# A change to a kernel

A Trainium2 kernel in raw Bass. Each change is traced through the code before it is run; then its result is given, and at the end why.

## The inputs

From the reference program:

~~~python
kernel_name = 'mk_decoder_postln_d1_seqx_r8_7aa371'
~~~

The reference program's inputs, by name, type and shape:

~~~text
x: float32 [2, 256, 256]
ctx_512: float32 [2, 512, 64]
L0_attn_Wq_down: float32 [64, 256]
L0_attn_bq_down: float32 [64]
L0_attn_Wkv_down: float32 [64, 256]
L0_attn_bkv_down: float32 [64]
L0_attn_Wq_up: float32 [128, 64]
L0_attn_bq_up: float32 [128]
L0_attn_Wk_up: float32 [128, 64]
L0_attn_bk_up: float32 [128]
L0_attn_Wv_up: float32 [256, 64]
L0_attn_bv_up: float32 [256]
L0_attn_Wo: float32 [256, 256]
L0_attn_bo: float32 [256]
L0_xattn_Wq: float32 [2048, 256]
L0_xattn_w_kc_q: float32 [16, 128, 192]
L0_xattn_w_kc_kv: float32 [16, 128, 64]
L0_xattn_W_qr: float32 [16, 192, 64]
L0_xattn_W_kr: float32 [16, 64, 64]
L0_xattn_Wo: float32 [256, 2048]
L0_ffn_gate: float32 [8, 256]
L0_ffn_expert_bias: float32 [8]
L0_ffn_w1: float32 [8, 128, 256]
L0_ffn_w2: float32 [8, 256, 128]
L0_ffn_w3: float32 [8, 128, 256]
L0_ffn_shared_w1: float32 [128, 256]
L0_ffn_shared_w2: float32 [256, 128]
L0_ffn_shared_w3: float32 [128, 256]
~~~

## The kernel

This version passes the check below. Parts that the changes do not touch are left out, as marked.

~~~python
from contextlib import ExitStack
import concourse.bass as bass
from concourse import mybir
F32 = mybir.dt.float32
F32R = mybir.dt.float32r
BF16 = mybir.dt.bfloat16
ACT = mybir.ActivationFunctionType
ALU = mybir.AluOpType
AX = mybir.AxisListType
P = 128
D = 256
T = 512
NT = T // P
SEQ = 256
NH = 16
HD = 16
NQUAD = NH // 4
NPAIR = NH // 2
LK = 512
DC = 64
NKC = LK // P
NE = 8
EPS = 1e-5
KROWS = 3 * HD
NUNIT = 2 * NPAIR
NGRP = 2 * NQUAD
ALAG = 2
LAG = 2
NQ = 2 * LAG + 1
def decoder_layer(nc, x, ctx, Wq_down, bq_down, Wkv_down, bkv_down, Wq_up, bq_up, Wk_up, bk_up, Wv_up,
                  bv_up, Wo, bo, xWq, w_kc_q, w_kc_kv, W_qr, W_kr, xWo, gate, expert_bias, w1, w2, w3,
                  sw1, sw2, sw3, rope_c, rope_s, kv_c, kv_s, out):
    stack = ExitStack()
    with stack:
        def sb(name, shape, dt=F32, scope=stack):
            return scope.enter_context(nc.sbuf_tensor(name, shape, dt))
        def sem(name):
            return stack.enter_context(nc.semaphore(name))
        cx = ExitStack()
# ... lines 40 to 51 left out
        ident = sb("ident", [P, P])
        identb = sb("identb", [P, P], BF16)
        ones64 = sb("ones64", [P, DC])
        eps_col = sb("eps_col", [P, 1])
        mhalf = sb("mhalf", [P, 1])
        own_rows = sb("own_rows", [4, 2])
        x_nat = sb("x_nat", [P, NT, D])
        x1 = sb("x1", [P, NT, D])
        x1T = sb("x1T", [P, 2, T])
# ... lines 61 to 64 left out
        KA = sb("KA", [P, 2 * LK], F32R)
        KB = sb("KB", [DC + 4, 2 * LK], F32R)
# ... lines 67 to 77 left out
        CT = sb("CT", [P, NQUAD, T], scope=early)
        CN = sb("CN", [P, NQUAD, T], scope=early)
# ... lines 80 to 105 left out
        QS = sb("QS", [P, NPAIR, T], F32R, scope=early)
        KS = sb("KS", [P, NPAIR, T], F32R, scope=early)
# ... lines 108 to 123 left out
        w2T = sb("w2T", [P, NE, D], BF16, scope=late)
        QA = sb("QA", [P, NQ, 2, SEQ], F32R, scope=late)
        QB = sb("QB", [DC + 4, NQ, 2, SEQ], F32R, scope=late)
# ... lines 127 to 131 left out
        w1n = sb("w1n", [P, NE, D], BF16, scope=late)
        w3n = sb("w3n", [P, NE, D], BF16, scope=late)
        w2n = sb("w2n", [P, 2, NE, P], BF16, scope=late)
        w13T = sb("w13T", [P, NE, 2, 2, P], BF16, scope=late)
# ... lines 136 to 142 left out
        before = sb("before", [P, NE, NE], scope=late)
# ... lines 144 to 147 left out
        ps = stack.enter_context(nc.psum_tensor("ps", [P, 8, 512], F32))
# ... lines 149 to 196 left out
        exp_sb = sem("exp_sb")
# ... lines 198 to 218 left out
        r_sb = [sem(f"r_sb{k}") for k in range(3)]
# ... lines 220 to 225 left out
        nT_sb = [sem(f"nT_sb{k}") for k in range(2)]
# ... lines 227 to 245 left out
        ew_ps = sem("ew_ps")
        ew_sb = sem("ew_sb")
        shw_ps = sem("shw_ps")
        shw_sb = sem("shw_sb")
# ... lines 250 to 261 left out
        scratch = nc.dram_tensor("head_scratch", [2, 2, NPAIR, 2 * HD, T], F32, kind="Internal").ap()
# ... lines 263 to 266 left out
        def _(sp):
            sp.dma_start(x_nat[:], x_rows).then_inc(ld_x, 16)
            sp.dma_start(wd_nat[0:DC, :], Wkv_down).then_inc(ld_down, 16)
            sp.dma_start(wd_nat[DC:P, :], Wq_down).then_inc(ld_down, 16)
# ... lines 271 to 294 left out
            def weights(g):
                hs = slice(4 * g, 4 * g + 4)
                sp.dma_start(wq[:, hs, :], xWq.rearrange("(h k) i -> k h i", k=P)[:, hs, :]).then_inc(ld_wg[g], 16)
                sp.dma_start(wcq[:, hs, :], w_kc_q.rearrange("h k q -> k h q")[:, hs, :]).then_inc(ld_wg[g], 16)
                sp.dma_start(wckv[:, hs, :], w_kc_kv.rearrange("h k d -> k h d")[:, hs, :]).then_inc(ld_wg[g], 16)
                sp.dma_start(wo[:, :, 512 * g:512 * g + 512], wo_view[:, :, 512 * g:512 * g + 512]).then_inc(ld_wg[g], 16)
            weights(0)
            def heads_out(half):
                for kq in range(2):
                    sp.wait_ge(hi_sb, 2 * half + kq + 1)
                    sp.dma_start(scratch[half, kq, :, 0:HD, :], dhi[:, kq, half, :].bitcast(F32)).then_inc(scratch_w[half], 16)
                    sp.wait_ge(lo_sb, 2 * half + kq + 1)
                    sp.dma_start(scratch[half, kq, :, HD:, :], dlo[:, kq, half, :].bitcast(F32)).then_inc(scratch_w[half], 16)
            def heads_in(half):
                sp.wait_ge(scratch_w[half], 64)
                if half == 0:
                    sp.wait_ge(ones_ready, 1)
                    sp.wait_ge(kv_rot, 10)
                for par in range(2):
                    k_rows, q_rows = (scratch[half, kq].rearrange("(p two) r t -> two r p t", two=2)[par] for kq in range(2))
                    r0, slots = 64 * par, slice(4 * half, 4 * half + 4)
                    for dst, src in [(KS[r0:r0 + HD], k_rows[0:HD]), (KS[r0 + HD:r0 + KROWS], k_rows),
                                     (QS[r0:r0 + 2 * HD], q_rows), (QS[r0 + 2 * HD:r0 + KROWS], q_rows[0:HD])]:
                        sp.dma_start(dst[:, slots, :].bitcast(F32), src).then_inc(stack_ld[half], 16)
            heads_out(0)
            heads_out(1)
# ... lines 321 to 334 left out
            sp.wait_ge(U_out, NPAIR)
            sp.wait_ge(exp_sb, 4 * NGRP)
            sp.dma_start(sw13n[:, 0, :], sw1).then_inc(ld_sh, 16)
            sp.dma_start(sw13n[:, 1, :], sw3).then_inc(ld_sh, 16)
# ... lines 339 to 342 left out
            for t in range(NT):
                sp.wait_ge(norm_sb[2], t + 1)
                sp.dma_start(out_rows[:, t, :], y[:, t, :]).then_inc(stored, 16)
            sp.wait_ge(stored, 16 * NT)
        @block.gpsimd
        def _(pool):
# ... lines 349 to 377 left out
            g.affine_select(out=sel[:].rearrange("p (g r) -> p g r", g=4), in_=sel[:].rearrange("p (g r) -> p g r", g=4),
                            pattern=[[-32, 4], [0, 32]], compare_op=ALU.not_equal, fill=1.0,
                            base=-HD, channel_multiplier=1).then_inc(consts, 1)
            g.tensor_copy(identb[:], ident[:]).then_inc(consts, 1)
            pool.wait_ge(ld_kv, 48)
            for b in range(2):
                bs = slice(NKC * b, NKC * b + NKC)
                H = DC // 2
# ... lines 386 to 394 left out
            for t in range(NT):
                g.tensor_tensor(x_nat[:, t, :], x_nat[:, t, :], bo_row[:], ALU.add).then_inc(xbo, 1)
            def reciprocal_root(k, t):
                pool.wait_ge(mv_sb[k], t + 1)
                g.tensor_tensor(rstd[:, k, t, 0:1], mv[:, k, t, 1:2], eps_col[:], ALU.add).then_inc(ve_sb[k], 1)
                pool.wait_ge(ve_sb[k], t + 1)
                g.tensor_tensor(rstd[:, k, t, 1:2], rstd[:, k, t, 0:1], mhalf[:], ALU.pow).then_inc(rstd_sb[k], 1)
            pool.wait_ge(consts, 8)
            for t in range(2):
                reciprocal_root(0, t)
            pool.wait_ge(exp_sb, 4 * NGRP)
            pool.wait_ge(M_out, NPAIR)
            pool.wait_ge(U_out, NPAIR)
            pool.dma_start(w1n[:], w1.rearrange("e h i -> h e i")).then_inc(ld_moe, 16)
            pool.dma_start(w3n[:], w3.rearrange("e h i -> h e i")).then_inc(ld_moe, 16)
            for c in range(2):
                pool.dma_start(w2n[:, c, :, :], w2[:, c * P:(c + 1) * P, :].rearrange("e p h -> p e h")).then_inc(ld_moe, 16)
            g.memset(before[:], 1.0).then_inc(const2, 1)
            pool.wait_ge(const2, 1)
            g.affine_select(out=before[:], in_=before[:], pattern=[[1, NE], [-1, NE]], compare_op=ALU.is_gt, fill=0.0,
                            base=0, channel_multiplier=0).then_inc(const2, 1)
            for n in range(NUNIT + LAG - 1):
                m = n - LAG
                if m >= 0:
                    s = m % 2
                    pool.wait_ge(xexp_sb, NKC * m + 2)
                    if m >= 2:
                        pool.wait_ge(xsum_done, m - 1)
                    g.tensor_tensor(psums[:, s, :], probs[:, s, 0, :], probs[:, s, 1, :], ALU.add).then_inc(xadd_sb, 1)
                    for kc in range(2, NKC):
                        pool.wait_ge(xexp_sb, NKC * m + kc + 1)
                        pool.wait_ge(xadd_sb, 3 * m + kc - 1)
                        g.tensor_tensor(psums[:, s, :], psums[:, s, :], probs[:, s, kc, :], ALU.add).then_inc(xadd_sb, 1)
                if n == 2:
                    reciprocal_root(0, 2)
                if n == 3:
                    reciprocal_root(0, 3)
                if n == NPAIR + LAG + 2:
                    reciprocal_root(1, 0)
                if n == NPAIR + LAG + 3:
                    reciprocal_root(1, 1)
            reciprocal_root(1, 2)
            reciprocal_root(1, 3)
            for t in range(NT):
                reciprocal_root(2, t)
        STEPS = 5
        PRE = 8
        @block.tensor
        def _(pe):
            def bank(k):
                return ps[:, k, :]
            pe.wait_ge(consts, 2)
            pe.wait_ge(ld_x, 16)
            for c in range(2):
                for t in range(NT):
                    mm = pe.transpose(ps[:, c, t * P:(t + 1) * P], x_nat[:, t, c * P:(c + 1) * P], ident[:])
                mm.then_inc(xT_ps, 1)
            pe.wait_ge(ld_down, 32)
# ... lines 453 to 490 left out
            def attn_max(i, j):
                b, g = i // NQUAD, i % NQUAD
                t, hp = 2 * b + j // 2, j % 2
                n = 4 * i + j
                if n == 0:
                    pe.wait_ge(kvT_sb, 2)
                    pe.wait_ge(kvT_lo, 1)
                if j == 0 and i < NQUAD and g % 2 == 0:
                    pe.wait_ge(stack_ld[g // 2], 8 * 16)
                if n >= 2:
                    pe.wait_ge(max_sb, n - 1)
                for k in range(2):
                    h = 4 * g + hp + 2 * k
                    r0 = 64 * (h % 2)
                    mm = pe.matmul(ps[:, n % 2, k * SEQ:(k + 1) * SEQ], QS[r0:r0 + KROWS, h // 2, t * P:(t + 1) * P],
                                   KS[r0:r0 + KROWS, h // 2, b * SEQ:(b + 1) * SEQ], start=True, stop=True)
                mm.then_inc(max_ps, 1)
            def attn_maxT(i):
                pe.wait_ge(msplit_sb, i + 1)
                pe.wait_ge(WoT_out, sum(1 for k in range(min(PRE + 4 * i + 6, STEPS * NPAIR)) if k % STEPS == 1))
                for u in range(2):
                    mm = pe.transpose(ps[0:8, 7, u * P:(u + 1) * P],
                                      msplit[:, i % 2, u, :, :].rearrange("p h s -> p (h s)"), ident[:])
                mm.then_inc(mT_ps, 1)
            def attn_exp(i, j):
                b, g = i // NQUAD, i % NQUAD
                h = 4 * g + j
                n = 4 * i + j
                r0 = 64 * (h % 2)
                if j == 0:
                    pe.wait_ge(m_ld[i], 64)
                if n >= 2:
                    pe.wait_ge(exp_sb, n - 1)
                for kc in range(2):
                    mm = pe.matmul(ps[:, 2 + n % 2, kc * SEQ:(kc + 1) * SEQ],
                                   KS[r0:r0 + KROWS + 2, h // 2, b * SEQ + kc * P:b * SEQ + (kc + 1) * P],
                                   QS[r0:r0 + KROWS + 2, h // 2, b * SEQ:(b + 1) * SEQ], start=True, stop=True)
                mm.then_inc(exp_ps, 1)
            def attn_pv(i):
                b, g = i // NQUAD, i % NQUAD
                pe.wait_ge(exp_sb, 4 * i + 4)
                if i >= 1:
                    pe.wait_ge(rcp_sb, i)
                for kc in range(2):
                    for hh in range(4):
                        mm = pe.matmul(ps[32 * hh:32 * hh + 32, 4, 0:SEQ], V1[:, 2 * b + kc, 4 * g + hh, :],
                                       probs[:, i % 2, hh, kc * SEQ:(kc + 1) * SEQ], start=(kc == 0), stop=(kc == 1),
                                       tile_position=(0, 32 * hh))
                mm.then_inc(pv_done, 1)
            def attn_sum(i):
                b, g = i // NQUAD, i % NQUAD
                if i == 0:
                    pe.wait_ge(consts, 8)
                pe.wait_ge(ct_sb, i + 1)
                pe.matmul(ps[:, 4, SEQ:2 * SEQ], sel[:], CT[:, g, b * SEQ:(b + 1) * SEQ], start=True, stop=True).then_inc(sum_ps, 1)
            def attn_proj(t, o, gs):
                pe.wait_ge(cn_sb, NQUAD * (t // 2 + 1))
                for g in gs:
                    mm = pe.matmul(o, CN[:, g, t * P:(t + 1) * P], WoPT[:, g, :], start=(g == 0), stop=(g == NQUAD - 1))
                if NQUAD - 1 in gs:
                    mm.then_inc(proj_ps[0], 1)
            def normed_T(k, src, t, bank_no):
                pe.wait_ge(norm_sb[k], t + 1)
                for c in range(2):
                    mm = pe.transpose(ps[:, bank_no, c * P:(c + 1) * P], src[:, t, c * P:(c + 1) * P], ident[:])
                mm.then_inc(nT_ps[k], 1)
# ... lines 557 to 572 left out
            def step_WoT(p):
                if p >= 1:
                    pe.wait_ge(WoT_out, p)
                if STEPS * p + 1 - PRE >= 6:
                    pe.wait_ge(mT_sb, min(NGRP, (STEPS * p - 1 - PRE) // 4))
                for k in range(2):
                    for c in range(2):
                        mm = pe.transpose(ps[:, 7, k * D + c * P:k * D + (c + 1) * P],
                                          wo[:, c, (2 * p + k) * P:(2 * p + k + 1) * P], ident[:])
                mm.then_inc(WoT_ps, 1)
            def step_D(p):
                if p == 0:
                    pe.wait_ge(ld_wqr, 48)
                pe.wait_ge(C_out, p + 1)
                for k in range(2):
                    o = ps[DC * k:DC * k + DC, 6, D:2 * D]
                    pe.matmul(o, wqr0[:, 2 * p + k, :], C_sb[:, k, :], start=True, stop=False)
                    mm = pe.matmul(o, wqr1[DC * k:DC * k + DC, p, :], C_sb[DC * k:DC * k + DC, 2, :], start=False, stop=True)
                mm.then_inc(D_ps, 1)
            def step_U(p):
                pe.wait_ge(WoT_out, p + 1)
                for k in range(2):
                    mm = pe.matmul(ps[DC * k:DC * k + DC, 5, 0:D], wckv[:, 2 * p + k, :], WoT_sb[:, k, :],
                                   start=True, stop=True)
                mm.then_inc(U_ps, 1)
            def step_M(p):
                pe.wait_ge(D_out, p + 1)
                pe.wait_ge(U_out, p + 1)
                for c in range(2):
                    mm = pe.matmul(ps[:, 5, D + c * P:D + (c + 1) * P], D_sb[:, c * P:(c + 1) * P], wkrT[:, p, :],
                                   start=True, stop=True)
                mm.then_inc(M_ps, 1)
            steps = [step_C, step_WoT, step_D, step_U, step_M]
            for k in range(PRE):
                steps[k % STEPS](k // STEPS)
            pe.wait_ge(kv_rot, 10)
            pe.wait_ge(half_sb, 1)
            pe.wait_ge(rot_tmp, 2)
            for j in range(2 * NKC):
                mm = pe.transpose(ps[:, j // NKC, (j % NKC) * P:(j % NKC + 1) * P],
                                  kv_dup[:, j, :, :].rearrange("p s d -> p (s d)"), ident[:])
            mm.then_inc(kvT_ps, 1)
            for i in range(NGRP + ALAG):
                for j in range(4):
                    if i < NGRP:
                        attn_max(i, j)
                    if i >= ALAG:
                        attn_exp(i - ALAG, j)
                    if i >= ALAG + 1 and j == 0:
                        attn_pv(i - ALAG - 1)
                    if i >= ALAG + 1 and j == 2:
                        attn_sum(i - ALAG - 1)
                    if i == NGRP and j < 2:
                        if j == 0:
                            pe.wait_ge(max_sb, 4 * NGRP)
                        attn_proj(j, ps[:, j, 0:D], range(NQUAD))
                    if i == NGRP + 1 and 1 <= j < 3:
                        normed_T(0, x1, j - 1, j - 1)
                    k = PRE + 4 * i + j
                    if k < STEPS * NPAIR:
                        steps[k % STEPS](k // STEPS)
                    if 1 <= i <= NGRP and j == 1:
                        attn_maxT(i - 1)
            def query(n):
                b, p = n // NPAIR, n % NPAIR
                if n == 0:
                    pe.wait_ge(nT_sb[0], 2)
                    pe.wait_ge(D_out, NPAIR)
                    pe.wait_ge(M_out, NPAIR)
                if n == NPAIR:
                    pe.wait_ge(nT_sb[0], 4)
                if n >= 1:
                    pe.wait_ge(qlo_sb, 2 * n)
# ... lines 646 to 650 left out
            def xmax(n, r):
                b = n // NPAIR
                hh, qt = r // 2, r % 2
                u = 4 * n + r
                s = n % NQ
                if r == 0:
                    pe.wait_ge(qhi_sb, 4 * n + 4)
                    pe.wait_ge(qlo_sb, 2 * n + 2)
                if u >= 2:
                    pe.wait_ge(xmax_sb, u - 1)
                q = slice(qt * P, qt * P + P)
                o = bank(u % 2)
                pe.matmul(o, QA[:, s, hh, q], KA[:, b * LK:(b + 1) * LK], start=True, stop=False)
                pe.matmul(o, QB[0:DC, s, hh, q], KB[0:DC, b * LK:(b + 1) * LK],
                          start=False, stop=True).then_inc(xmax_ps, 1)
            def xmaxT(n):
                pe.wait_ge(xmsplit_sb, n + 1)
                pe.wait_ge(qlo_sb, 2 * min(NUNIT, n + 3))
                for qt in range(2):
                    mm = pe.transpose(ps[0:4, 6, qt * P:(qt + 1) * P],
                                      xmsplit[:, n % 4, qt, :, :].rearrange("p h s -> p (h s)"), ident[:])
                mm.then_inc(xmT_ps, 1)
            def xexp(n, kc):
                b = n // NPAIR
                u = NKC * n + kc
                s = n % NQ
                if kc == 0:
                    pe.wait_ge(xm_sb, 2 * n + 2)
                if u >= 2:
                    pe.wait_ge(xexp_sb, u - 1)
                k0 = b * LK + kc * P
                o = bank(2 + u % 2)
                pe.matmul(o, KA[:, k0:k0 + P], QA[:, s, :, :], start=True, stop=False)
                pe.matmul(o, KB[:, k0:k0 + P], QB[:, s, :, :], start=False, stop=True).then_inc(xexp_ps, 1)
            def xsum(n):
                if n == NUNIT - 1:
                    pe.wait_ge(xlast_sb, NKC - 1)
                else:
                    pe.wait_ge(xadd_sb, 3 * n + 3)
                for hh in range(2):
                    mm = pe.matmul(ps[DC * hh:DC * hh + DC, 4 + n % 2, SEQ:2 * SEQ], ones64[:],
                                   psums[:, n % 2, hh * SEQ:(hh + 1) * SEQ], start=True, stop=True)
                mm.then_inc(xsum_done, 1)
            def xpv(n, kc):
                b = n // NPAIR
                pe.wait_ge(xexp_sb, NKC * n + kc + 1)
                if kc == 0 and n >= 2:
                    pe.wait_ge(ctxn_sb, n - 1)
                for hh in range(2):
                    mm = pe.matmul(ps[DC * hh:DC * hh + DC, 4 + n % 2, 0:SEQ], kv_dup[:, NKC * b + kc, 0, :],
                                   probs[:, n % 2, kc, hh * SEQ:(hh + 1) * SEQ], start=(kc == 0), stop=(kc == NKC - 1))
                if kc == NKC - 1:
                    mm.then_inc(xpv_done, 1)
            def expert_weights(m):
                e = m // 2
                if m == 0:
                    pe.wait_ge(r_sb[0], NT)
                    pe.wait_ge(ld_moe, 64)
                if m in (1, 3):
                    pe.wait_ge(nT_sb[0], 3 + m // 2)
                if m >= 1:
                    pe.wait_ge(ew_sb, m)
                if m >= 8 and m % 2 == 0:
                    pe.wait_ge(shw_sb, m // 2 - 3)
                o = ps[:, 7, 0:SEQ].bitcast(BF16)
                if m % 2 == 0:
                    for w, src in enumerate([w1n, w3n]):
                        for c in range(2):
                            k = 2 * w + c
                            mm = pe.transpose(o[:, k * P:(k + 1) * P], src[:, e, c * P:(c + 1) * P], identb[:])
                else:
                    for c in range(2):
                        mm = pe.transpose(o[:, c * P:(c + 1) * P], w2n[:, c, e, :], identb[:])
                mm.then_inc(ew_ps, 1)
            def shared_weights(r):
                if r == 0:
                    pe.wait_ge(ld_sh, 80)
                pe.wait_ge(ew_sb, NE + 2 * r)
                for c in range(2):
                    if r < 2:
                        mm = pe.transpose(ps[:, 7, c * P:(c + 1) * P], sw13n[:, r, c * P:(c + 1) * P], ident[:])
                    elif r == 2:
                        mm = pe.transpose(ps[:, 7, c * P:(c + 1) * P], sw2n[:, c, :], ident[:])
                    else:
                        mm = pe.transpose(ps[:, 7, c * NE:(c + 1) * NE], gate_n[:, c * P:(c + 1) * P], ident[0:NE, 0:NE])
                mm.then_inc(shw_ps, 1)
            def out_proj(t, p):
                o = ps[:, 7, 0:SEQ] if t < 2 else ps[:, t - 2, 0:SEQ]
                pe.wait_ge(ctxn_sb, NPAIR * (t // 2) + p + 1)
                if t == 0 and p == 0:
                    pe.wait_ge(ew_sb, 2 * NE)
                if t == 1 and p == 0:
                    pe.wait_ge(r_sb[1], 1)
                if t >= 2 and p == 0:
                    pe.wait_ge(xmax_sb, 4 * NUNIT)
                mm = pe.matmul(o, ctxn[:, p, t * P:(t + 1) * P], U_sb[:, p, :], start=(p == 0), stop=(p == NPAIR - 1))
                if p == NPAIR - 1:
                    mm.then_inc(proj_ps[1], 1)
            def gate_scores(b, o):
                pe.wait_ge(nT_sb[1], 2 * b + 2)
                for u in range(2):
                    t = 2 * b + u
                    for c in range(2):
                        mm = pe.matmul(o[:, u * NE:(u + 1) * NE], x2T[:, c, t * P:(t + 1) * P], gateT[:, c, :],
                                       start=(c == 0), stop=(c == 1))
                mm.then_inc(gate_ps, 1)
# ... lines 757 to 786 left out
            def down(q):
# ... lines 788 to 791 left out
                for u in range(2):
                    o = ps[:, 2 + b, u * D:(u + 1) * D]
                    if e < 0:
                        mm = pe.matmul(o, hsh[:, b, u * P:(u + 1) * P], sw2T[:], start=(u == 0), stop=False,
                                       skip_group_check=True)
                    else:
                        mm = pe.matmul(o, hid[:, q % 2, u * P:(u + 1) * P], w2T[:, e, :], start=False,
                                       stop=(e == NE - 1), skip_group_check=True)
                mm.then_inc(down_done, 1)
            query(0)
            query(1)
            for n in range(NUNIT + LAG + 1):
                for r in range(4):
                    if n < NUNIT:
                        xmax(n, r)
                    if n >= LAG + 1:
                        xpv(n - LAG - 1, r)
                    if LAG <= n < NUNIT + LAG:
                        xexp(n - LAG, r)
                    if n == 0 and r == 0:
                        attn_pv(NGRP - 1)
                    if n == 0 and r == 2:
                        attn_sum(NGRP - 1)
                    if n in (1, 2) and r >= 2:
                        if n == 1 and r == 2:
                            pe.wait_ge(mT_sb, NGRP)
                            pe.wait_ge(WoT_out, NPAIR)
                        if n == 2 and r == 2:
                            pe.wait_ge(r_sb[0], 3)
                        attn_proj(1 + n, ps[:, 7, 0:D], (2 * (r - 2), 2 * (r - 2) + 1))
                    if n in (3, 4) and r == 2:
                        pe.wait_ge(ew_sb, 2 * n - 5)
                        normed_T(0, x1, n - 1, 7)
                    if 3 <= n < 3 + NE and r % 2 == 1:
                        expert_weights(2 * (n - 3) + r // 2)
                    if NE - 1 <= n < NE + 3 and r == 0:
                        shared_weights(n - NE + 1)
                    if n == NE + 3:
                        out_proj(0, 2 * r)
                        out_proj(0, 2 * r + 1)
                    if n == NE + 4 and r >= 1:
                        for p in range(3 * (r - 1), min(3 * r, NPAIR)):
                            out_proj(1, p)
                    if n == NE + 5 and r == 3:
                        normed_T(1, x2, 0, 7)
                    if n == NE + 6 and r == 1:
                        pe.wait_ge(nT_sb[1], 1)
                        normed_T(1, x2, 1, 7)
                    if n == NE + 6 and r == 3:
                        gate_scores(0, ps[:, 7, 0:SEQ])
# ... lines 842 to 892 left out
        def _(act):
            a = nc.scalar
            act.wait_ge(xT_ps, 1)
            a.activation(xT[:, 0, :], ps[:, 0, :], ACT.Copy).then_inc(xT_act, 1)
            act.wait_ge(wu_ps, 1)
            a.activation(WuT[:], ps[:, 3, 0:P], ACT.Copy).then_inc(wu_sb, 1)
            a.activation(WvT[:], ps[0:DC, 3, P:3 * P], ACT.Copy).then_inc(wu_sb, 1)
            act.wait_ge(lat_ps, 1)
            act.wait_ge(ld_bias, 8 * 16)
            a.activation(lat[:], ps[:, 6, :], ACT.Identity, bias=bias_d[:, 0:1]).then_inc(lat_sb, 1)
            for kq in range(2):
# ... lines 904 to 906 left out
                act.wait_ge(half_sb, kq + 1)
                a.activation(dhi[:, kq, 0, :], dense[:, kq, 0, :], ACT.Copy).then_inc(hi_sb, 1)
            for kq in range(2):
                act.wait_ge(rot_sb, kq + 1)
                a.activation(dhi[:, kq, 1, :], dense[:, kq, 1, :], ACT.Copy).then_inc(hi_sb, 1)
            act.wait_ge(wkr_ps, 1)
            a.activation(wkrT[:].rearrange("p a b -> p (a b)"), ps[:, 6:8, :].rearrange("p a b -> p (a b)"),
                         ACT.Copy).then_inc(wkr_sb, 1)
            def attn_exp(i, j):
                n = 4 * i + j
                act.wait_ge(exp_ps, n + 1)
                if j == 0 and i >= 2:
                    act.wait_ge(pv_done, i - 1)
                a.activation(probs[:, i % 2, j, :], ps[:, 2 + n % 2, :], ACT.Exp, scale=0.25).then_inc(exp_sb, 1)
            def step_C(p):
                act.wait_ge(C_ps, p + 1)
                if p >= 1:
                    act.wait_ge(D_ps, p)
                a.activation(C_sb[:].rearrange("p a b -> p (a b)"),
                             ps[:, 5:7, :].rearrange("p a b -> p (a b)")[:, 0:3 * D], ACT.Copy).then_inc(C_out, 1)
            def step_WoT(p):
                act.wait_ge(WoT_ps, p + 1)
                if p >= 1:
                    act.wait_ge(U_ps, p)
                a.activation(WoT_sb[:].rearrange("p a b -> p (a b)"), ps[:, 7, :], ACT.Copy).then_inc(WoT_out, 1)
            def step_D(p):
                act.wait_ge(D_ps, p + 1)
                if p >= 1:
                    act.wait_ge(M_ps, p)
                a.activation(D_sb[:], ps[:, 6, D:2 * D], ACT.Copy).then_inc(D_out, 1)
            def step_U(p):
                act.wait_ge(U_ps, p + 1)
                a.activation(U_sb[:, p, :], ps[:, 5, 0:D], ACT.Copy).then_inc(U_out, 1)
            def step_M(p):
                act.wait_ge(M_ps, p + 1)
                a.activation(M_sb[:, :, p, :], ps[:, 5, D:2 * D].rearrange("p (c m) -> p c m", c=2), ACT.Copy).then_inc(M_out, 1)
            steps = [step_C, step_WoT, step_D, step_U, step_M]
            def attn_ct(i):
                b, g = i // NQUAD, i % NQUAD
                act.wait_ge(pv_done, i + 1)
                a.activation(CT[:, g, b * SEQ:(b + 1) * SEQ], ps[:, 4, 0:SEQ], ACT.Copy).then_inc(ct_sb, 1)
            def normed_T(k, dst, t, bank_no):
                act.wait_ge(nT_ps[k], t + 1)
                a.activation(dst[:, :, t * P:(t + 1) * P], ps[:, bank_no, 0:D].rearrange("p (c q) -> p c q", c=2),
                             ACT.Copy).then_inc(nT_sb[k], 1)
            for k in range(PRE):
                steps[k % STEPS](k // STEPS)
            act.wait_ge(kvT_ps, 1)
            a.activation(KA[:], ps[:, 0:2, :].rearrange("p a b -> p (a b)"), ACT.Copy).then_inc(kvT_sb, 1)
            act.wait_ge(ones_ready, 2)
            act.wait_ge(kvT_sb, 1)
            a.activation(KB[0:DC, :], KA[0:DC, :].bitcast(F32), ACT.Copy).then_inc(kvT_sb, 1)
            for i in range(NGRP + ALAG):
                for j in range(4):
                    if i >= ALAG:
                        attn_exp(i - ALAG, j)
                    if i >= ALAG + 1 and j == 0:
                        attn_ct(i - ALAG - 1)
                    if i == NGRP + 1 and 1 <= j < 3:
                        normed_T(0, x1T, j - 1, j - 1)
                    k = PRE + 4 * i + j
                    if k < STEPS * NPAIR:
                        steps[k % STEPS](k // STEPS)
                    if 1 <= i <= NGRP and j == 1:
                        act.wait_ge(mT_ps, i)
                        if i >= 3:
                            act.wait_ge(m_ld[i - 3], 64)
                        a.activation(mT[:, (i - 1) % 2, :], ps[0:8, 7, 0:SEQ], ACT.Copy).then_inc(mT_sb, 1)
            def query_hi(n):
                act.wait_ge(q_ps, n + 1)
                for rows in range(2):
                    for hh in range(2):
                        h = slice(DC * hh, DC * hh + DC)
                        o = h if rows == 0 else slice(DC * (1 - hh), DC * (1 - hh) + DC)
                        a.activation(QA[o, n % NQ, hh, :], ps[h, 6, 0:SEQ], ACT.Copy).then_inc(qhi_sb, 1)
            def xexp(n, kc):
                u = NKC * n + kc
                act.wait_ge(xexp_ps, u + 1)
                if kc == 0 and n >= 2:
                    act.wait_ge(xpv_done, n - 1)
                    act.wait_ge(xadd_sb, 3 * n - 3)
                a.activation(probs[:, n % 2, kc, :], ps[:, 2 + u % 2, :], ACT.Exp).then_inc(xexp_sb, 1)
            def expert_weights(m):
                e = m // 2
                act.wait_ge(ew_ps, m + 1)
                o = ps[:, 7, 0:SEQ].bitcast(BF16)
                if m % 2 == 0:
                    a.activation(w13T[:, e, :, :, :].rearrange("p a b c -> p (a b c)"), o[:, 0:4 * P], ACT.Copy).then_inc(ew_sb, 1)
                else:
                    a.activation(w2T[:, e, :], o[:, 0:2 * P], ACT.Copy).then_inc(ew_sb, 1)
            def shared_weights(r):
                act.wait_ge(shw_ps, r + 1)
                if r < 2:
                    a.activation(sw13T[:, r].rearrange("p b c -> p (b c)"), ps[:, 7, 0:SEQ], ACT.Copy).then_inc(shw_sb, 1)
                elif r == 2:
                    a.activation(sw2T[:], ps[:, 7, 0:SEQ], ACT.Copy).then_inc(shw_sb, 1)
                else:
                    a.activation(gateT[:].rearrange("p a b -> p (a b)"), ps[:, 7, 0:2 * NE], ACT.Copy).then_inc(shw_sb, 1)
            def gate_exp(b, o):
                act.wait_ge(gate_ps, b + 1)
                a.activation(gexp[:, 2 * b:2 * b + 2].rearrange("p a b -> p (a b)"), o[:, 0:2 * NE], ACT.Exp,
                             scale=-1.0).then_inc(gexp_sb, 1)
            def scaled_T(q):
                act.wait_ge(xeT_ps, q + 1)
                a.activation(xe[:, q // NE, q % NE].rearrange("p c q -> p (c q)"),
                             ps[:, 6 + q % 2, 0:SEQ].bitcast(BF16), ACT.Copy).then_inc(xe_sb, 1)
            def silu(q):
                act.wait_ge(up_done, q + 1)
                if q >= 2:
                    act.wait_ge(hid_sb, q - 1)
                a.activation(sil[:, q % 2, :], ps[:, 4 + q % 2, 0:SEQ], ACT.Silu).then_inc(sil_sb, 1)
            act.wait_ge(mask_set, 3)
            query_hi(0)
            query_hi(1)
            for n in range(NUNIT + LAG + 1):
                for r in range(4):
                    if LAG <= n < NUNIT + LAG:
                        xexp(n - LAG, r)
                    if r == 1 and n + 2 < NUNIT:
                        query_hi(n + 2)
                    if n == 0 and r == 0:
                        attn_ct(NGRP - 1)
                    if n in (3, 4) and r == 2:
                        normed_T(0, x1T, n - 1, 7)
                    if 3 <= n < 3 + NE and r % 2 == 1:
                        expert_weights(2 * (n - 3) + r // 2)
                    if NE - 1 <= n < NE + 3 and r == 0:
                        shared_weights(n - NE + 1)
                    if n == NE + 5 and r == 3:
                        normed_T(1, x2T, 0, 7)
                    if n == NE + 6 and r == 1:
                        normed_T(1, x2T, 1, 7)
                    if n == NE + 6 and r == 3:
                        gate_exp(0, ps[:, 7, 0:SEQ])
                    if n >= NUNIT + 1:
                        scaled_T(4 * (n - NUNIT - 1) + r)
                if n < NUNIT:
                    act.wait_ge(xmT_ps, n + 1)
                    for hh in range(2):
                        a.activation(QB[DC:DC + 4, n % NQ, hh, :], ps[0:4, 6, 0:SEQ], ACT.Copy,
                                     scale=own_rows[0:4, hh:hh + 1]).then_inc(xm_sb, 1)
            for q in range(4):
                silu(q)
            normed_T(1, x2T, 2, 0)
            normed_T(1, x2T, 3, 1)
            silu(4)
            gate_exp(1, ps[:, 0, :])
# ... lines 1054 to 1062 left out
        def _(dve):
# ... lines 1064 to 1098 left out
            v.tensor_tensor(KA[DC:P, :], ps[DC:P, 0:2, :].rearrange("p a b -> p (a b)"), KA[DC:P, :].bitcast(F32),
                            ALU.subtract).then_inc(kvT_lo, 1)
            def attn_norm(i):
                b, g = i // NQUAD, i % NQUAD
                dve.wait_ge(sum_ps, i + 1)
                if i >= 1:
                    dve.wait_ge(cn_sb, i)
                v.reciprocal(rcp[:], ps[:, 4, SEQ:2 * SEQ]).then_inc(rcp_sb, 1)
                dve.wait_ge(rcp_sb, i + 1)
                c = slice(b * SEQ, (b + 1) * SEQ)
                v.tensor_tensor(CN[:, g, c], CT[:, g, c], rcp[:], ALU.mult).then_inc(cn_sb, 1)
            def norm_stats(k, t, src, base):
                if k < 2:
                    dve.wait_ge(proj_ps[k], t + 1)
                else:
                    dve.wait_ge(down_done, (NE + 1) * (t // 2 + 1))
                v.tensor_tensor(resid[:, t, :], src, base[:, t, :], ALU.add).then_inc(r_sb[k], 1)
                dve.wait_ge(r_sb[k], t + 1)
                v.bn_stats(stats[:, t, :], resid[:, t, :]).then_inc(st_sb[k], 1)
                dve.wait_ge(st_sb[k], t + 1)
                v.bn_aggr(mv[:, k, t, :], stats[:, t, :]).then_inc(mv_sb[k], 1)
            def norm_apply(k, t, dst):
                dve.wait_ge(rstd_sb[k], t + 1)
                v.tensor_scalar(dst[:, t, :], resid[:, t, :], mv[:, k, t, 0:1], rstd[:, k, t, 1:2], ALU.subtract,
                                ALU.mult).then_inc(norm_sb[k], 1)
            for i in range(NGRP + ALAG):
                if i == NGRP + 1:
                    for t in range(2):
                        norm_apply(0, t, x1)
                for j in range(4):
                    if i < NGRP:
                        n = 4 * i + j
                        u, hp = j // 2, j % 2
                        dve.wait_ge(max_ps, n + 1)
                        if j == 0 and i >= 2:
                            dve.wait_ge(msplit_sb, i - 1)
                        v.tensor_reduce(mneg[:, i % 2, u, hp:4:2],
                                        ps[:, n % 2, :].rearrange("p (h k) -> p h k", h=2), AX.X, ALU.max,
                                        negate=True).then_inc(max_sb, 1)
                if i < NGRP:
                    dve.wait_ge(max_sb, 4 * i + 4)
                    if i >= 2:
# ... lines 1141 to 1144 left out
                    v.tensor_tensor(msplit[:, i % 2, :, :, 1], mneg[:, i % 2], mhi[:, i % 2].bitcast(F32),
                                    ALU.subtract).then_inc(msplit_sb, 1)
                if i >= ALAG + 1:
                    attn_norm(i - ALAG - 1)
                if i == NGRP:
                    dve.wait_ge(xbo, NT)
                    for t in range(2):
                        norm_stats(0, t, ps[:, t, 0:D], x_nat)
            def query_lo(n):
                for hh in range(2):
                    dve.wait_ge(qhi_sb, 4 * n + 4)
                    h = slice(DC * hh, DC * hh + DC)
                    v.tensor_tensor(QB[0:DC, n % NQ, hh, :], ps[h, 6, 0:SEQ], QA[h, n % NQ, hh, :].bitcast(F32),
                                    ALU.subtract).then_inc(qlo_sb, 1)
            def xmax(n, r):
                u = 4 * n + r
                hh, qt = r // 2, r % 2
                dve.wait_ge(xmax_ps, u + 1)
                v.tensor_reduce(xmneg[:, n % 4, qt, hh:hh + 1], ps[:, u % 2, :], AX.X, ALU.max,
                                negate=True).then_inc(xmax_sb, 1)
            def xmax_split(n):
                dve.wait_ge(xmax_sb, 4 * n + 4)
                if n >= 4:
                    dve.wait_ge(xmT_ps, n - 3)
                v.tensor_copy(xmhi[:, n % 4], xmneg[:, n % 4]).then_inc(xmhi_sb, 1)
                dve.wait_ge(xmhi_sb, n + 1)
                v.tensor_copy(xmsplit[:, n % 4, :, :, 0], xmhi[:, n % 4].bitcast(F32))
                v.tensor_tensor(xmsplit[:, n % 4, :, :, 1], xmneg[:, n % 4], xmhi[:, n % 4].bitcast(F32),
                                ALU.subtract).then_inc(xmsplit_sb, 1)
            def xrecip(n):
                dve.wait_ge(xsum_done, n + 1)
                dve.wait_ge(xpv_done, n + 1)
                if n >= 2:
                    dve.wait_ge(ctxn_sb, n - 1)
                v.reciprocal(xrcp[:, n % 2, :], ps[:, 4 + n % 2, SEQ:2 * SEQ]).then_inc(xrcp_sb, 1)
            def xnorm(n):
                b, p = n // NPAIR, n % NPAIR
                dve.wait_ge(xrcp_sb, n + 1)
                v.tensor_tensor(ctxn[:, p, b * SEQ:(b + 1) * SEQ], ps[:, 4 + n % 2, 0:SEQ], xrcp[:, n % 2, :],
                                ALU.mult).then_inc(ctxn_sb, 1)
# ... lines 1185 to 1212 left out
            def scaled(b, e):
                if e == 0:
                    dve.wait_ge(route[b], 9)
                q = NE * b + e
                if q >= 4:
                    dve.wait_ge(xeT_ps, q - 3)
                for u in range(2):
                    ins = v.tensor_scalar(xs[:, q % 4, u, :], x2[:, 2 * b + u, :], gsc[:, 3, 2 * b + u, e:e + 1], None, ALU.mult)
                ins.then_inc(xs_sb, 1)
            query_lo(0)
            query_lo(1)
            for n in range(NUNIT + LAG + 2):
                if n == 3:
                    norm_apply(0, 2, x1)
                if n == 4:
                    norm_apply(0, 3, x1)
                if n in (2, 3):
                    norm_stats(0, n, ps[:, 7, 0:D], x_nat)
                if n == NPAIR + LAG + 2:
                    norm_stats(1, 0, ps[:, 7, 0:SEQ], x1)
                if n == NPAIR + LAG + 3:
                    norm_apply(1, 0, x2)
                    norm_stats(1, 1, ps[:, 7, 0:SEQ], x1)
                if n == NPAIR + LAG + 4:
                    norm_apply(1, 1, x2)
                if n == NPAIR + LAG + 5:
                    routing(0)
                if n < NUNIT:
                    xmax(n, 0)
                if n >= LAG + 2:
                    xrecip(n - LAG - 2)
                if n < NUNIT:
                    xmax(n, 1)
                if n >= LAG + 2:
                    xnorm(n - LAG - 2)
                if n < NUNIT:
                    xmax(n, 2)
                if n == 0:
                    attn_norm(NGRP - 1)
                if n + 2 < NUNIT:
                    query_lo(n + 2)
                if n < NUNIT:
                    xmax(n, 3)
                    xmax_split(n)
                if n == NUNIT:
                    for e in range(4):
                        scaled(0, e)
                if n == NUNIT + 1:
                    for kc in range(1, NKC):
                        dve.wait_ge(xexp_sb, NKC * (NUNIT - 1) + kc + 1)
                        if kc == 1:
                            dve.wait_ge(xsum_done, NUNIT - 2)
                        else:
                            dve.wait_ge(xlast_sb, kc - 1)
                        s = (NUNIT - 1) % 2
                        v.tensor_tensor(psums[:, s, :], probs[:, s, 0, :] if kc == 1 else psums[:, s, :], probs[:, s, kc, :],
                                        ALU.add).then_inc(xlast_sb, 1)
                    for e in range(4, NE):
                        scaled(0, e)
            def hidden(q):
                dve.wait_ge(sil_sb, q + 1)
                b, e = q // (NE + 1), q % (NE + 1) - 1
                dst = hsh[:, b, :] if e < 0 else hid[:, q % 2, :]
                if q >= 2:
                    dve.wait_ge(down_done, q - 1)
                v.tensor_tensor(dst, sil[:, q % 2, :], ps[:, 4 + q % 2, SEQ:2 * SEQ], ALU.mult).then_inc(hid_sb, 1)
# ... lines 1279 to 1304 left out
_INS = ['x', 'ctx_512', 'L0_attn_Wq_down', 'L0_attn_bq_down', 'L0_attn_Wkv_down', 'L0_attn_bkv_down', 'L0_attn_Wq_up',
# ... lines 1306 to 1309 left out
def rotary_tables():
# ... lines 1311 to 1315 left out
    rope_c = np.tile(cos.T, (4, 2))
    rope_s = np.concatenate([np.tile(-sin.T, (2, 2)), np.tile(sin.T, (2, 2))], 0)
# ... lines 1318 to 1323 left out
def kernel(**inputs):
# ... lines 1325 to 1329 left out
    for name, a in [(n, inputs[n]) for n in _INS] + list(zip(["rope_c", "rope_s", "kv_c", "kv_s"], rotary_tables())):
        a = np.ascontiguousarray(a)
        arrays[f"in_{name}"] = a
        args.append(nc.dram_tensor(f"in_{name}", a.shape, mybir.dt.from_np(a.dtype), kind="ExternalInput").ap())
    args.append(nc.dram_tensor("out_0", (2, SEQ, D), F32, kind="ExternalOutput").ap())
# ... lines 1335 to 1338 left out
~~~

## The check

Each version is built for the chip and then run in the instruction-level simulator with its race detector on. The run must end, and the outputs must be finite and agree with the reference within bounds. A version can fail by a data race, a semaphore race, a deadlock, NaN or inf, wrong values, a read of memory that it has not written, or a refusal by the build. The simulator fills memory that was never written with NaN and refuses most reads of bytes that still belong to an earlier tile.

## Change 1, to the kernel above

~~~diff
--- before.py
+++ after.py
@@ -24,7 +24,7 @@
 KROWS = 3 * HD
 NUNIT = 2 * NPAIR
 NGRP = 2 * NQUAD
-ALAG = 2
+ALAG = 3
 LAG = 2
 NQ = 2 * LAG + 1
 def decoder_layer(nc, x, ctx, Wq_down, bq_down, Wkv_down, bkv_down, Wq_up, bq_up, Wk_up, bk_up, Wv_up,
@@ -425,10 +425,8 @@
                         pool.wait_ge(xexp_sb, NKC * m + kc + 1)
                         pool.wait_ge(xadd_sb, 3 * m + kc - 1)
                         g.tensor_tensor(psums[:, s, :], psums[:, s, :], probs[:, s, kc, :], ALU.add).then_inc(xadd_sb, 1)
-                if n == 2:
-                    reciprocal_root(0, 2)
-                if n == 3:
-                    reciprocal_root(0, 3)
+                if n in (3, 4):
+                    reciprocal_root(0, n - 1)
                 if n == NPAIR + LAG + 2:
                     reciprocal_root(1, 0)
                 if n == NPAIR + LAG + 3:
@@ -612,7 +610,7 @@
                 mm = pe.transpose(ps[:, j // NKC, (j % NKC) * P:(j % NKC + 1) * P],
                                   kv_dup[:, j, :, :].rearrange("p s d -> p (s d)"), ident[:])
             mm.then_inc(kvT_ps, 1)
-            for i in range(NGRP + ALAG):
+            for i in range(NGRP + ALAG - 1):
                 for j in range(4):
                     if i < NGRP:
                         attn_max(i, j)
@@ -676,6 +674,8 @@
                 s = n % NQ
                 if kc == 0:
                     pe.wait_ge(xm_sb, 2 * n + 2)
+                if u == 0:
+                    pe.wait_ge(exp_sb, 4 * NGRP)
                 if u >= 2:
                     pe.wait_ge(xexp_sb, u - 1)
                 k0 = b * LK + kc * P
@@ -701,31 +701,26 @@
                                    probs[:, n % 2, kc, hh * SEQ:(hh + 1) * SEQ], start=(kc == 0), stop=(kc == NKC - 1))
                 if kc == NKC - 1:
                     mm.then_inc(xpv_done, 1)
-            def expert_weights(m):
-                e = m // 2
-                if m == 0:
-                    pe.wait_ge(r_sb[0], NT)
+            def expert_weights(e):
+                if e == 0:
+                    pe.wait_ge(nT_sb[0], NT)
                     pe.wait_ge(ld_moe, 64)
-                if m in (1, 3):
-                    pe.wait_ge(nT_sb[0], 3 + m // 2)
-                if m >= 1:
-                    pe.wait_ge(ew_sb, m)
-                if m >= 8 and m % 2 == 0:
-                    pe.wait_ge(shw_sb, m // 2 - 3)
-                o = ps[:, 7, 0:SEQ].bitcast(BF16)
-                if m % 2 == 0:
-                    for w, src in enumerate([w1n, w3n]):
-                        for c in range(2):
-                            k = 2 * w + c
-                            mm = pe.transpose(o[:, k * P:(k + 1) * P], src[:, e, c * P:(c + 1) * P], identb[:])
                 else:
+                    pe.wait_ge(ew_sb, 2 * e)
+                o = ps[:, 7, :].bitcast(BF16)
+                for w, src in enumerate([w1n, w3n]):
                     for c in range(2):
-                        mm = pe.transpose(o[:, c * P:(c + 1) * P], w2n[:, c, e, :], identb[:])
+                        k = 2 * w + c
+                        pe.transpose(o[:, k * P:(k + 1) * P], src[:, e, c * P:(c + 1) * P], identb[:])
+                for c in range(2):
+                    mm = pe.transpose(o[:, (4 + c) * P:(5 + c) * P], w2n[:, c, e, :], identb[:])
                 mm.then_inc(ew_ps, 1)
             def shared_weights(r):
                 if r == 0:
                     pe.wait_ge(ld_sh, 80)
-                pe.wait_ge(ew_sb, NE + 2 * r)
+                    pe.wait_ge(ew_sb, 2 * NE)
+                else:
+                    pe.wait_ge(shw_sb, r)
                 for c in range(2):
                     if r < 2:
                         mm = pe.transpose(ps[:, 7, c * P:(c + 1) * P], sw13n[:, r, c * P:(c + 1) * P], ident[:])
@@ -738,7 +733,7 @@
                 o = ps[:, 7, 0:SEQ] if t < 2 else ps[:, t - 2, 0:SEQ]
                 pe.wait_ge(ctxn_sb, NPAIR * (t // 2) + p + 1)
                 if t == 0 and p == 0:
-                    pe.wait_ge(ew_sb, 2 * NE)
+                    pe.wait_ge(shw_sb, 4)
                 if t == 1 and p == 0:
                     pe.wait_ge(r_sb[1], 1)
                 if t >= 2 and p == 0:
@@ -808,24 +803,25 @@
                         xpv(n - LAG - 1, r)
                     if LAG <= n < NUNIT + LAG:
                         xexp(n - LAG, r)
-                    if n == 0 and r == 0:
-                        attn_pv(NGRP - 1)
-                    if n == 0 and r == 2:
-                        attn_sum(NGRP - 1)
-                    if n in (1, 2) and r >= 2:
-                        if n == 1 and r == 2:
+                    if n == 0:
+                        attn_exp(NGRP - 1, r)
+                    if n < 2 and r == 0:
+                        attn_pv(NGRP - 2 + n)
+                    if n < 2 and r == 2:
+                        attn_sum(NGRP - 2 + n)
+                    if n in (2, 3) and r >= 2:
+                        if n == 2 and r == 2:
                             pe.wait_ge(mT_sb, NGRP)
                             pe.wait_ge(WoT_out, NPAIR)
-                        if n == 2 and r == 2:
+                        if n == 3 and r == 2:
                             pe.wait_ge(r_sb[0], 3)
-                        attn_proj(1 + n, ps[:, 7, 0:D], (2 * (r - 2), 2 * (r - 2) + 1))
-                    if n in (3, 4) and r == 2:
-                        pe.wait_ge(ew_sb, 2 * n - 5)
-                        normed_T(0, x1, n - 1, 7)
-                    if 3 <= n < 3 + NE and r % 2 == 1:
-                        expert_weights(2 * (n - 3) + r // 2)
-                    if NE - 1 <= n < NE + 3 and r == 0:
-                        shared_weights(n - NE + 1)
+                        attn_proj(n, ps[:, 7, 0:D], (2 * (r - 2), 2 * (r - 2) + 1))
+                    if n in (4, 5) and r == 0:
+                        normed_T(0, x1, n - 2, 7)
+                    if n in (6, 7, 8, 9) and r % 2 == 0:
+                        expert_weights(2 * (n - 6) + r // 2)
+                    if n == NE + 2:
+                        shared_weights(r)
                     if n == NE + 3:
                         out_proj(0, 2 * r)
                         out_proj(0, 2 * r + 1)
@@ -956,7 +952,7 @@
             act.wait_ge(ones_ready, 2)
             act.wait_ge(kvT_sb, 1)
             a.activation(KB[0:DC, :], KA[0:DC, :].bitcast(F32), ACT.Copy).then_inc(kvT_sb, 1)
-            for i in range(NGRP + ALAG):
+            for i in range(NGRP + ALAG - 1):
                 for j in range(4):
                     if i >= ALAG:
                         attn_exp(i - ALAG, j)
@@ -986,14 +982,11 @@
                     act.wait_ge(xpv_done, n - 1)
                     act.wait_ge(xadd_sb, 3 * n - 3)
                 a.activation(probs[:, n % 2, kc, :], ps[:, 2 + u % 2, :], ACT.Exp).then_inc(xexp_sb, 1)
-            def expert_weights(m):
-                e = m // 2
-                act.wait_ge(ew_ps, m + 1)
-                o = ps[:, 7, 0:SEQ].bitcast(BF16)
-                if m % 2 == 0:
-                    a.activation(w13T[:, e, :, :, :].rearrange("p a b c -> p (a b c)"), o[:, 0:4 * P], ACT.Copy).then_inc(ew_sb, 1)
-                else:
-                    a.activation(w2T[:, e, :], o[:, 0:2 * P], ACT.Copy).then_inc(ew_sb, 1)
+            def expert_weights(e):
+                act.wait_ge(ew_ps, e + 1)
+                o = ps[:, 7, :].bitcast(BF16)
+                a.activation(w13T[:, e, :, :, :].rearrange("p a b c -> p (a b c)"), o[:, 0:4 * P], ACT.Copy).then_inc(ew_sb, 1)
+                a.activation(w2T[:, e, :], o[:, 4 * P:6 * P], ACT.Copy).then_inc(ew_sb, 1)
             def shared_weights(r):
                 act.wait_ge(shw_ps, r + 1)
                 if r < 2:
@@ -1024,14 +1017,16 @@
                         xexp(n - LAG, r)
                     if r == 1 and n + 2 < NUNIT:
                         query_hi(n + 2)
-                    if n == 0 and r == 0:
-                        attn_ct(NGRP - 1)
-                    if n in (3, 4) and r == 2:
-                        normed_T(0, x1T, n - 1, 7)
-                    if 3 <= n < 3 + NE and r % 2 == 1:
-                        expert_weights(2 * (n - 3) + r // 2)
-                    if NE - 1 <= n < NE + 3 and r == 0:
-                        shared_weights(n - NE + 1)
+                    if n == 0:
+                        attn_exp(NGRP - 1, r)
+                    if n < 2 and r == 0:
+                        attn_ct(NGRP - 2 + n)
+                    if n in (4, 5) and r == 0:
+                        normed_T(0, x1T, n - 2, 7)
+                    if n in (6, 7, 8, 9) and r % 2 == 0:
+                        expert_weights(2 * (n - 6) + r // 2)
+                    if n == NE + 2:
+                        shared_weights(r)
                     if n == NE + 5 and r == 3:
                         normed_T(1, x2T, 0, 7)
                     if n == NE + 6 and r == 1:
@@ -1121,7 +1116,7 @@
                 dve.wait_ge(rstd_sb[k], t + 1)
                 v.tensor_scalar(dst[:, t, :], resid[:, t, :], mv[:, k, t, 0:1], rstd[:, k, t, 1:2], ALU.subtract,
                                 ALU.mult).then_inc(norm_sb[k], 1)
-            for i in range(NGRP + ALAG):
+            for i in range(NGRP + ALAG - 1):
                 if i == NGRP + 1:
                     for t in range(2):
                         norm_apply(0, t, x1)
@@ -1222,12 +1217,10 @@
             query_lo(0)
             query_lo(1)
             for n in range(NUNIT + LAG + 2):
-                if n == 3:
-                    norm_apply(0, 2, x1)
-                if n == 4:
-                    norm_apply(0, 3, x1)
-                if n in (2, 3):
-                    norm_stats(0, n, ps[:, 7, 0:D], x_nat)
+                if n in (4, 5):
+                    norm_apply(0, n - 2, x1)
+                if n in (3, 4):
+                    norm_stats(0, n - 1, ps[:, 7, 0:D], x_nat)
                 if n == NPAIR + LAG + 2:
                     norm_stats(1, 0, ps[:, 7, 0:SEQ], x1)
                 if n == NPAIR + LAG + 3:
@@ -1247,8 +1240,8 @@
                     xnorm(n - LAG - 2)
                 if n < NUNIT:
                     xmax(n, 2)
-                if n == 0:
-                    attn_norm(NGRP - 1)
+                if n < 2:
+                    attn_norm(NGRP - 2 + n)
                 if n + 2 < NUNIT:
                     query_lo(n + 2)
                 if n < NUNIT:
~~~

### Trace

1. Hunks in order.
 - `ALAG = 3`: lag of attn_exp, attn_pv, attn_sum, attn_ct and attn_norm.
 - Pool: `reciprocal_root(0, n - 1)` at n = 3, 4 (rstd, ve_sb, rstd_sb).
 - PE, ACT and DVE loops: `range(NGRP + ALAG - 1)`, still 10 trips.
 - PE xexp: u == 0 waits `exp_sb, 4 * NGRP` (banks 2, 3).
 - PE expert_weights: one group per expert in bank 7, all 512 fp32 columns. The r_sb[0], `nT_sb 3 + m // 2` and shw_sb waits go; an `nT_sb[0], NT` wait comes.
 - shared_weights: waits ew_sb 16, then shw_sb r. out_proj waits shw_sb 4.
 - PE cross loop: attn_exp(7, r) at n = 0, pv/sum 6 and 7 at n = 0, 1, attn_proj 2 and 3 at n = 2, 3, normed_T 2 and 3 at n = 4, 5 (r = 0), experts at n = 6..9, shared at n = 10.
 - ACT: matching moves; w2T copied from columns 4P:6P.
 - DVE: norm_apply(0, 2/3) at n = 4, 5, norm_stats(0, 2/3) at n = 3, 4, attn_norm 6 and 7 at n = 0, 1.

2. First loop. Trip i = 3 runs attn_exp(0), i = 4 adds attn_pv(0) and attn_sum(0), and i = 9 runs attn_exp(6), attn_pv(5), attn_sum(5). Units 0..6 of exp and 0..5 of pv fall here; the rest fall in the cross loop, so nothing is lost or repeated. At i = 8, attn_proj(0) waits cn_sb 4; DVE has attn_norm(3) at its i = 7, fed by attn_sum(3) on PE at i = 7. It proceeds.

3. Handover at n = 0. PE attn_exp(7,0) has index 28 and waits exp_sb 27; attn_pv(6) waits exp_sb 28 and rcp_sb 6, both from the first loop. ACT runs attn_exp(7,0), whose pv_done 6 is attn_pv(5), then attn_ct(6). attn_sum(6) at r = 2 waits ct_sb 7. DVE attn_norm(6) waits sum_ps 7. No cycle appears among these.
 PE attn_exp(7,3) waits exp_sb 30, which ACT gives after `query_hi(n + 2)` at r = 1. That needs query(2) issued on PE before r = 3; its call lies in lines left out, so this order cannot be confirmed here.

4. Does attn_sum(7) at n = 1, r = 2 close a cycle? It waits ct_sb 8; ACT attn_ct(7) follows ACT's `act.wait_ge(xmT_ps, n + 1)` at the end of n = 0. xmaxT's call is left out. In the earlier kernel, though, the PE xexp at r = 2 of trip n+1 waits an exponential that ACT issues after that same xmT_ps wait, so xmaxT(n) must already precede that point for n ≥ 1. If n = 0 has no special placement, attn_sum(7) is served.

5. Banks 2 and 3. Could xexp(0,0) overwrite scores that ACT has not read? `if u == 0: pe.wait_ge(exp_sb, 4 * NGRP)` waits for all 32 exponentials, covering both banks. For probs, xexp(0) writes slot 0 after xexp_ps, whose matmuls follow pv(6) and pv(7) on PE; the Trainium skill's TensorE page states that matmuls complete in program order. These buffers are ordered.

6. Early and late scope. attn_exp(7) now reads QS and KS after query_hi(0) may have written QA. Whether QA overlaps QS or KS in SBUF depends on allocations left out, so no finding rests on it.

7. Bank 7, attn_proj(2) then (3). attn_proj(2) at n = 2 waits cn_sb 8 (attn_norm(7) at DVE n = 1), mT_sb 8 and WoT_out 8. DVE n = 3 runs norm_stats(0,2), reads `ps[:, 7, 0:D]` and raises r_sb[0] to 3. PE n = 3, r = 2 waits r_sb[0] 3 before attn_proj(3) writes the same columns, finishing at r = 3 with proj_ps[0] = 4. That pair is guarded.

8. Bank 7, attn_proj(3) then normed_T(0, x1, 2, 7). DVE at n = 4 runs, in text order:
 - `if n in (4, 5): norm_apply(0, n - 2, x1)`: waits rstd_sb[0] 3 and raises norm_sb[0] to 3;
 - `if n in (3, 4): norm_stats(0, n - 1, ps[:, 7, 0:D], x_nat)`: for t = 3 waits proj_ps[0] 4, reads bank 7, raises r_sb[0] to 4.
 PE at n = 4, r = 0 runs normed_T(0, x1, 2, 7): `pe.wait_ge(norm_sb[k], t + 1)`, that is norm_sb[0] ≥ 3, then two transposes into `ps[:, 7, 0:256]`.
 Is there anything that makes PE wait for r_sb[0] = 4? The norm_sb increment comes from the instruction before the DVE read, so it cannot cover that read. The other PE waits in that trip are checked next.

9. Other PE waits at n = 4, r = 0, beside xmax(4,0)'s qhi_sb 20 and qlo_sb 10, both raised in trip 2.
 - xmax(4,0), u = 16, waits xmax_sb 15: DVE xmax(3,2), in trip 3.
 - xpv(1,0) waits xexp_sb 5; `n >= 2` is false, so no ctxn_sb wait.
 - xexp(2,0), u = 8, waits xm_sb 6 and xexp_sb 7: ACT work that needs at most earlier DVE trips.
 Left-out calls of query and xmaxT before this point concern at most DVE trip 3: xmaxT(3) waits xmsplit_sb 4 and qlo_sb 12, both raised in trip 3. Trip 4's norm_stats(0,3) read follows all of those on the DVE.
 In the earlier kernel the guard was indirect: normed_T waited `ew_sb, 2 * n - 5` = 1, and expert_weights(0) had waited `r_sb[0], NT`. Both lines were removed; the new expert_weights at n = 6 waits only nT_sb[0] 4, after the transposes.
 So once norm_apply(0,2) completes, the PE transpose writes and the DVE tensor_tensor reads identical bytes of bank 7, unordered. PE may overwrite the t = 3 projection before it enters resid. The Trainium skill's PSUM page adds that a TensorE write beside a VectorE read of one bank × quadrant is itself a collision error.

10. normed_T(0, x1, 3, 7) at n = 5 against ACT's copy of t = 2: PE xexp(3,0), u = 12, precedes it and waits xexp_sb 11, that is xexp(2,2), which ACT issues at n = 4, r = 2 after its normed_T at r = 0. ACT is FIFO, so this one is covered.

11. Expert packing. Six transposes of 128 bf16 take 1536 bytes of the 2048-byte bank; ACT copies 0:4P and 4P:6P, raising ew_sb twice. The next expert waits `ew_sb, 2 * e`. shared_weights(0) waits 16, then each r waits shw_sb r, and out_proj waits 4. Counts agree.

12. Weighing. Step 8 is a missing order on every schedule: no chain of the printed waits runs from the DVE read of bank 7 in norm_stats(0,3) to the PE transposes of normed_T(0, x1, 2, 7). Damaged t = 3 values could follow, but the race detector should object first. The query placement in step 3 and the scope overlap in step 6 remain open on unseen lines and rank below. Forecast: a data race on PSUM bank 7 at cross-loop trip 4.

Verdict before the run: it fails with a data race (chance of passing: 4 in 100).

### Result

The version failed with a data race.

~~~text
PsumBankConflict: PSUM bank conflict (core 0): PE WRITE(ps) and the earlier DVE READ(ps) both use PSUM bank 7, partitions 0-31, and nothing orders them: the earlier instruction is DVE instruction #145 and engine PE is only synchronized with DVE instructions through #144.
Prior Instruction I-3248 : DVE TensorTensor wait:S[proj_ps0]>=4 out=[dt.float32@resid_set+768:[[1024, 128], [1, 256]]] in=[dt.float32@ps_set+3584:[[4096, 128], [1, 256]], dt.float32@x_nat_set+768:[[1024, 128], [1, 256]]] op=AluOpType.add  update:S[r_sb0]++1
Current Instruction I-1203 :  PE Matmult wait:S[norm_sb0]>=3 out=[dt.float32@ps_set+3584:[[4096, 128], [1, 128]]] in=[dt.float32@ident_set:[[128, 128], [1, 128]], dt.float32@x1_set+512:[[1024, 128], [1, 128]]] start_tensor_calc=True stop_tensor_calc=True is_transpose=True tile_size=(128, 128) tile_position=(0, 0) 
~~~

## Trying a fix

Steps 8 and 9 found this: I-3248 is norm_stats(0, 3), waiting proj_ps0 >= 4 and raising r_sb0; I-1203 is the first transpose of normed_T(0, x1, 2, 7), waiting only norm_sb0 >= 3. A repair needs PE to wait for r_sb[0] at NT before writing bank 7.

~~~diff
--- before.py
+++ after.py
@@ -818,4 +818,5 @@
                         attn_proj(n, ps[:, 7, 0:D], (2 * (r - 2), 2 * (r - 2) + 1))
                     if n in (4, 5) and r == 0:
+                        pe.wait_ge(r_sb[0], NT)
                         normed_T(0, x1, n - 2, 7)
                     if n in (6, 7, 8, 9) and r % 2 == 0:
~~~

The fourth r_sb[0] increment belongs to the DVE addition that reads bank 7, so PE cannot write before it completes. That addition waits only for proj_ps[0] at 4, raised at PE trip 3, after norm_apply(0, 2), which PE awaited already; no cycle appears. At n = 5 the wait is already met. The run had passed the moved attn_exp(7), which speaks against the open points of steps 3 and 6. Later bank 7 counts agree, though left-out consumers remain a risk. Chance of passing: 88 in 100.

The patched version passed the check.

The run confirms that the PE wait on r_sb[0] orders the read and closes no cycle; the patched version was not run on a chip. The patch cures the fault. At n = 4 it holds the transposes, and the PE work queued behind them, until that add completes. In the forecast, "which PE awaited already" is false: PE's norm_sb[0] wait stands inside `normed_T`, after the new wait. There is still no cycle: that wait needs norm_apply(0, 2) in any case, and the add that follows it on DVE needs only proj_ps[0] at 4, which PE raised in trip 3. No other printed place needs mending.

## Why change 1 failed

The deciding rule is that a PE write must be ordered after an earlier DVE read of the same bank × quadrant, by a direct wait or through a chain of waits. The message reports that nothing orders them, and the Trainium skill's PSUM page says two engines on one bank × quadrant together raise a collision with wrong data, so a chip that overlaps them is harmed.

Before the change, PE ran expert_weights(0) at n = 3, r = 1, and its `r_sb[0], NT` wait came ahead of normed_T(0, x1, 2, 7) at r = 2, so that wait ordered the DVE read. The `pe.wait_ge(ew_sb, 2 * n - 5)` ordered ACT's copy of the expert weights out of bank 7.

The trace in hindsight. Steps 8 and 9 decided it, and the first run bore them out.

Step 1 is false in "all 512 fp32 columns": the view spans them, but the six transposes write 6 × 128 bf16, which fill 384 fp32 columns. Step 9 is false in "waits only nT_sb[0] 4": expert_weights(0) also waits `ld_moe, 64`, which does not order the read.

Steps 3, 4 and 6 rested on left-out lines or a guess. The patched version settles them in the simulator: no hang and no scope overlap was reported there. Step 10's claim, that ACT's copy of t = 2 is covered before the t = 3 transpose, held in that run too, with no wait added for it.

To carry over. When a change moves or removes a group of instructions on a shared PSUM bank, check whether a wait it drops was the only guard on another engine's last read of that bank, and whether the remaining semaphore is raised after that read, not before it.
